# Twelve-head attention with adjacency bias, residual and layer norm over 128 graphs

A Trainium2 kernel in raw Bass, and a series of changes to it. Each change is traced through the code, then its result is given.

The kernel walks 128 graphs in 32 quads of four, two quads per loop trip, with `x_sb`, `adj_sb`, `qkT`, `v_sb` and `xb_sb` held twice by quad parity. The sync engine loads inputs and stores results; the tensor engine transposes, projects through hi/lo split products, scores and attends; the scalar engine evacuates PSUM and takes exponentials. The vector engine adds the adjacency bias, finds row maxima and masks, and normalises; gpsimd folds, scales probabilities and adds the output bias to the residual. Softmax work on the next graph and projections of the next quad are interleaved with the current graph. Hand-overs go by counted semaphores; in the quad loop the awaited values are, but for that of `b_loaded`, expressions in the trip, quad and graph index.

## The reference

~~~python
import numpy as np
import jax
import jax.numpy as jnp
def _softmax(x, axis=-1):
    return jax.nn.softmax(x, axis=axis)
def _gelu(x):
    return jax.nn.gelu(x, approximate=True)
def _silu(x):
    return jax.nn.silu(x)
def _sigmoid(x):
    return jax.nn.sigmoid(x)
def _layernorm(x, axis=-1, eps=1e-05):
    m = jnp.mean(x, axis=axis, keepdims=True)
    v = jnp.var(x, axis=axis, keepdims=True)
    return (x - m) / jnp.sqrt(v + eps)
def _scatter_add(tgt, idx, src, axis=0):
    return tgt.at[idx].add(src)
def _segment_sum(src, seg, n):
    return jax.ops.segment_sum(src, seg, n)
kernel_name = 'mk_adj_resnorm_d1_adj_r2_a13a8f'
def setup_inputs(seed: int=0):
    np.random.seed(seed)
    _w = jnp.asarray
    def _rec_inputs():
        import jax
        import jax.numpy as jnp
        _gk = jax.random.key(seed)
        x = -0.0001538 + 1 * jax.random.normal(jax.random.fold_in(_gk, 1), (128, 128, 384), jnp.float32)
        _a = jax.random.bernoulli(jax.random.fold_in(_gk, 2), 0.0625, (128, 128, 128))
        _a = jnp.logical_or(_a, jnp.swapaxes(_a, -1, -2))
        _a = jnp.logical_or(_a, jnp.eye(128, dtype=bool))
        _af = _a.astype(jnp.float32)
        _af = _af * jax.random.uniform(jax.random.fold_in(_gk, 3), (128, 128, 128), jnp.float32, 0.05, 4.42607)
        adj = _af
        return (x, adj)
    x, adj = _rec_inputs()
    def _L0_gnn_setup():
        import jax, jax.numpy as jnp
        import numpy as np
        NUM_HEADS = 12
        HIDDEN = 384
        HEAD = HIDDEN // NUM_HEADS
        SCALE = HIDDEN ** (-0.5)
        key = jax.random.key(seed)
        ks = jax.random.split(key, 8)
        B, N = (16, 256)
        std = HIDDEN ** (-0.5)
        return {'x': jax.random.normal(ks[0], (B, N, HIDDEN), dtype=jnp.float32), 'encoding_bias': jax.random.normal(ks[1], (B, N, N), dtype=jnp.float32), 'Wq': jax.random.normal(ks[2], (HIDDEN, HIDDEN), dtype=jnp.float32) * std, 'Wk': jax.random.normal(ks[3], (HIDDEN, HIDDEN), dtype=jnp.float32) * std, 'Wv': jax.random.normal(ks[4], (HIDDEN, HIDDEN), dtype=jnp.float32) * std, 'bv': jax.random.normal(ks[5], (HIDDEN,), dtype=jnp.float32) * 0.01, 'Wo': jax.random.normal(ks[6], (HIDDEN, HIDDEN), dtype=jnp.float32) * std, 'bo': jax.random.normal(ks[7], (HIDDEN,), dtype=jnp.float32) * 0.01}
    _L0_gnn_all = _L0_gnn_setup()
    _L0_gnn_in = {k: v for k, v in _L0_gnn_all.items() if k in ('Wq', 'Wk', 'Wv', 'bv', 'Wo', 'bo')}
    del _L0_gnn_all
    return {'x': x, 'adj': adj, 'L0_gnn_Wq': _L0_gnn_in['Wq'], 'L0_gnn_Wk': _L0_gnn_in['Wk'], 'L0_gnn_Wv': _L0_gnn_in['Wv'], 'L0_gnn_bv': _L0_gnn_in['bv'], 'L0_gnn_Wo': _L0_gnn_in['Wo'], 'L0_gnn_bo': _L0_gnn_in['bo']}
def reference(x, adj, L0_gnn_Wq, L0_gnn_Wk, L0_gnn_Wv, L0_gnn_bv, L0_gnn_Wo, L0_gnn_bo):
    import jax
    import jax.numpy as jnp
    def _L0_gnn_ref(x, encoding_bias, Wq, Wk, Wv, bv, Wo, bo):
        import jax, jax.numpy as jnp
        import numpy as np
        NUM_HEADS = 12
        HIDDEN = 384
        HEAD = HIDDEN // NUM_HEADS
        SCALE = HIDDEN ** (-0.5)
        B, N, _ = x.shape
        q = (x @ Wq.T).reshape(B, N, NUM_HEADS, HEAD)
        k = (x @ Wk.T).reshape(B, N, NUM_HEADS, HEAD)
        v = (x @ Wv.T + bv).reshape(B, N, NUM_HEADS, HEAD)
        a = jnp.einsum('bnhd,bmhd->bhnm', q, k) * SCALE + encoding_bias[:, None, :, :]
        pad_mask = jnp.all(a == 0, axis=-1)
        a = jnp.where(pad_mask[..., None], -jnp.inf, a)
        a = jax.nn.softmax(a, axis=-1)
        a = jnp.nan_to_num(a)
        o = jnp.einsum('bhnm,bmhd->bnhd', a, v).reshape(B, N, HIDDEN)
        return o @ Wo.T + bo
    x = _layernorm(x + _L0_gnn_ref(x, adj, L0_gnn_Wq, L0_gnn_Wk, L0_gnn_Wv, L0_gnn_bv, L0_gnn_Wo, L0_gnn_bo), axis=-1)
    return x
_drawn_inputs = setup_inputs
def setup_inputs(seed=0):
    import zlib
    import numpy as np
    out = dict(_drawn_inputs(seed))
    spreads = {}
    factors = {'L0_gnn_bv': 5.273, 'L0_gnn_bo': 5.82}
    for name, (base, spread) in spreads.items():
        noise = np.random.default_rng([zlib.crc32(name.encode()), seed]).standard_normal(out[name].shape)
        drawn = base * np.exp(spread * noise) if base else spread * noise
        out[name] = jnp.asarray(drawn.astype(out[name].dtype))
    for name, factor in factors.items():
        out[name] = (out[name] * factor).astype(out[name].dtype)
    return out
~~~

## The kernel

This version passes the check below.

~~~python
import concourse.bass as bass
from concourse import mybir
from contextlib import ExitStack
BATCH, N, HIDDEN, HEADS = 128, 128, 384, 12
HEAD = HIDDEN // HEADS
P = 128
CHUNKS = HIDDEN // P
ROWS = P // HEAD
QUAD = 4
QUADS = BATCH // QUAD
TOK = QUAD * N
QK = 2 * CHUNKS
HALF = HEADS // 2
SCALE = float(HIDDEN) ** -0.5
EPS = 1e-5
BIG = 3.0e38
LN_STEPS = 4
MASK_STEPS = 6
def attention_kernel(nc, x, adj, wq_t, wk_t, wv_t, wo_t, bv, bo, out):
    f32 = mybir.dt.float32
    f32r = mybir.dt.float32r
    ACT = mybir.ActivationFunctionType
    ALU = mybir.AluOpType
    AX = mybir.AxisListType
    ctx = ExitStack()
    with ctx:
        def sb(name, shape, dt=f32):
            return ctx.enter_context(nc.sbuf_tensor(name, shape, dt))
        def bank(name):
            return ctx.enter_context(nc.psum_tensor(name, [P, 512], f32))
        def sem(name):
            return ctx.enter_context(nc.semaphore(name))
        x_sb = [sb(f"x_sb{p}", [P, QUAD, HIDDEN]) for p in range(2)]
        xb_sb = [sb(f"xb_sb{p}", [P, QUAD, HIDDEN]) for p in range(2)]
        adj_sb = [sb(f"adj_sb{p}", [P, QUAD, N]) for p in range(2)]
        xT_hi = sb("xT_hi", [P, CHUNKS, TOK], f32r)
        xT_lo = sb("xT_lo", [P, CHUNKS, TOK], f32r)
        qkT = [sb(f"qkT{p}", [P, QK, TOK]) for p in range(2)]
        v_sb = [sb(f"v_sb{p}", [P, QUAD, HIDDEN]) for p in range(2)]
        neg_a = [sb(f"neg_a{p}", [P, HEADS, N]) for p in range(2)]
        neg_max = [sb(f"neg_max{p}", [P, HEADS]) for p in range(2)]
        row_sum = [sb(f"row_sum{p}", [P, HEADS]) for p in range(2)]
        probs = [sb(f"probs{p}", [P, HEADS, N]) for p in range(2)]
        fold = sb("fold", [P, HEADS, N // 2])
        neg_sum = sb("neg_sum", [P, HEADS])
        live = sb("live", [P, HEADS])
        inv_sum = sb("inv_sum", [P, HEADS])
        row_scale = sb("row_scale", [P, HEADS])
        pT = sb("pT", [P, HEADS, N])
        oT_hi = sb("oT_hi", [P, CHUNKS, N], f32r)
        oT_lo = sb("oT_lo", [P, CHUNKS, N], f32r)
        y_sb = sb("y_sb", [P, HIDDEN])
        stats = sb("stats", [P, 6])
        mean_var = sb("mean_var", [P, 2])
        var_eps = sb("var_eps", [P, 1])
        minus_half = sb("minus_half", [P, 1])
        inv_std = sb("inv_std", [P, 1])
        out_sb = sb("out_sb", [P, QUAD, HIDDEN])
        w_raw = sb("w_raw", [P, CHUNKS, 4 * HIDDEN])
        w_hi = sb("w_hi", [P, CHUNKS, 4 * HIDDEN], f32r)
        w_lo = sb("w_lo", [P, CHUNKS, 4 * HIDDEN], f32r)
        bv_sb = sb("bv_sb", [P, HIDDEN])
        bo_sb = sb("bo_sb", [P, HIDDEN])
        ident = sb("ident", [P, P])
        score_bank = [bank(f"score_bank{i}") for i in range(2)]
        pT_bank = [bank(f"pT_bank{i}") for i in range(2)]
        proj_bank = [bank(f"proj_bank{i}") for i in range(2)]
        oT_bank = bank("oT_bank")
        y_bank = bank("y_bank")
        w_loaded, b_loaded = sem("w_loaded"), sem("b_loaded")
        x_loaded = [sem(f"x_loaded{p}") for p in range(2)]
        adj_loaded = [sem(f"adj_loaded{p}") for p in range(2)]
        out_stored = [sem(f"out_stored{b}") for b in range(QUAD)]
        ident_steps = sem("ident_steps")
        w_prep, w_steps = sem("w_prep"), sem("w_steps")
        xT_psum = sem("xT_psum")
        xT_hi_done = sem("xT_hi_done")
        xT_lo_done = sem("xT_lo_done")
        qk_psum = sem("qk_psum")
        qk_done = sem("qk_done")
        v_psum = sem("v_psum")
        v_done = sem("v_done")
        scores_psum = sem("scores_psum")
        neg_a_done = sem("neg_a_done")
        exp_done = sem("exp_done")
        fold_done = sem("fold_done")
        mask_steps = sem("mask_steps")
        scale_done = sem("scale_done")
        probs_done = sem("probs_done")
        pT_psum = sem("pT_psum")
        pT_done = sem("pT_done")
        oT_psum = sem("oT_psum")
        oT_hi_done = sem("oT_hi_done")
        oT_lo_done = sem("oT_lo_done")
        y_psum = sem("y_psum")
        ln_steps = sem("ln_steps")
        inv_std_done = sem("inv_std_done")
        out_done = sem("out_done")
        xb_done = sem("xb_done")
        block = ctx.enter_context(nc.Block())
        def ahead(j, p, n):
            return j + (p + n) // 2, (p + n) % 2
        def next_graph(j, p, b):
            return (j, p, b + 1) if b + 1 < QUAD else (*ahead(j, p, 1), 0)
        def over_quads(eng, quad):
            with eng.Fori(0, QUADS // 2 - 1) as j:
                for p in range(2):
                    quad(j, p, True, True)
            for p in range(2):
                quad(QUADS // 2 - 1, p, p == 0, False)
        @block.sync
        def _(sp):
            for b in range(QUAD):
                sp.sem_inc(out_stored[b], 16)
            def load_x(graph, p):
                sp.dma_start(x_sb[p][:, :, :], x[bass.ds(graph, QUAD), :, :]
                             .rearrange("b n f -> n b f")).then_inc(x_loaded[p], 16)
            def load_adj(graph, p):
                sp.dma_start(adj_sb[p][:, :, :], adj[bass.ds(graph, QUAD), :, :]
                             .rearrange("b n m -> n b m")).then_inc(adj_loaded[p], 16)
            load_x(0, 0)
            for i, w in enumerate((wq_t, wk_t, wv_t, wo_t)):
                sp.dma_start(w_raw[:, :, i * HIDDEN:(i + 1) * HIDDEN],
                             w.rearrange("(c p) o -> p c o", p=P)).then_inc(w_loaded, 16)
            load_x(QUAD, 1)
            load_adj(0, 0)
            for vec, tile in ((bv, bv_sb), (bo, bo_sb)):
                sp.dma_start(tile[:, :], vec.rearrange("(a f) -> a f", a=1).broadcast_to([P, HIDDEN]))\
                  .then_inc(b_loaded, 16)
            def quad(j, p, has_next, has_after):
                q = 2 * j + p
                for value in (q + 1, *(QUAD * q + n for n in range(2 * QUAD + 1)), 16 * q + 1):
                    sp.compute_val(value)
                if has_after:
                    sp.wait_ge(xT_psum, QUAD * q + QUAD)
                    sp.wait_ge(xb_done, q + 1)
                    load_x(QUAD * q + 2 * QUAD, p)
                if has_next:
                    sp.wait_ge(neg_a_done, 16 * q + 1)
                    load_adj(QUAD * q + QUAD, 1 - p)
                for b in range(QUAD):
                    sp.wait_ge(out_done, QUAD * q + b + 1)
                    sp.dma_start(out[bass.ds(QUAD * q + b, 1), :, :].rearrange("b n f -> n (b f)"),
                                 out_sb[:, b, :]).then_inc(out_stored[b], 16)
            over_quads(sp, quad)
            for b in range(QUAD):
                sp.wait_ge(out_stored[b], 16 * (QUADS + 1))
        @block.tensor
        def _(pe):
            def split_product(dst, stat_hi, stat_lo, mov_hi, mov_lo):
                for c in range(CHUNKS):
                    nc.tensor.matmul(dst, stat_hi(c), mov_hi(c), start=(c == 0), stop=False)
                    nc.tensor.matmul(dst, stat_hi(c), mov_lo(c), start=False, stop=False)
                    last = nc.tensor.matmul(dst, stat_lo(c), mov_hi(c), start=False, stop=(c == CHUNKS - 1))
                return last
            def transpose_x(j, p, b):
                q = 2 * j + p
                if b == 0:
                    pe.wait_ge(x_loaded[p], 16 * (j + 1))
                if b >= 2:
                    pe.wait_ge(xT_lo_done, QUAD * q + b - 1)
                elif not (isinstance(q, int) and q == 0):
                    pe.wait_ge(v_done, QUAD * q + b - 1)
                for c in range(CHUNKS):
                    last = nc.tensor.transpose(proj_bank[b % 2][:, c * P:(c + 1) * P],
                                               x_sb[p][:, b, c * P:(c + 1) * P], ident[:, :])
                last.then_inc(xT_psum, 1)
            def project_qk(j, p, k):
                q = 2 * j + p
                if k == 0:
                    pe.wait_ge(xT_lo_done, QUAD * q + QUAD)
                if k in (2, 4):
                    pe.wait_ge(qk_done, QK * q + k)
                elif k in (3, 5):
                    pe.wait_ge(v_done, QUAD * q + (k - 1) // 2)
                split_product(proj_bank[QK_BANK[k]][:, :],
                              lambda c: w_hi[:, c, k * P:(k + 1) * P], lambda c: w_lo[:, c, k * P:(k + 1) * P],
                              lambda c: xT_hi[:, c, :], lambda c: xT_lo[:, c, :]).then_inc(qk_psum, 1)
            def project_v(j, p, b):
                q = 2 * j + p
                pe.wait_ge(qk_done, QK * q + (1, 3, 5, 6)[b])
                tok = slice(b * N, (b + 1) * N)
                split_product(proj_bank[V_BANK[b]][:, 0:HIDDEN],
                              lambda c: xT_hi[:, c, tok], lambda c: xT_lo[:, c, tok],
                              lambda c: w_hi[:, c, 2 * HIDDEN:3 * HIDDEN],
                              lambda c: w_lo[:, c, 2 * HIDDEN:3 * HIDDEN]).then_inc(v_psum, 1)
            def scores(j, p, b, pair):
                t = QUAD * (2 * j + p) + b
                if b == 0 and pair == 0:
                    pe.wait_ge(qk_done, QK * (2 * j + p) + QK)
                if pair == 1 or not (isinstance(t, int) and t == 0):
                    pe.wait_ge(neg_a_done, 4 * t + 2 * pair)
                tok = slice(b * N, (b + 1) * N)
                for c in range(CHUNKS):
                    for r in range(2):
                        row = slice(HEAD * (2 * pair + r), HEAD * (2 * pair + r + 1))
                        last = nc.tensor.matmul(score_bank[r][:, c * N:(c + 1) * N], qkT[p][row, c, tok],
                                                qkT[p][row, CHUNKS + c, tok], start=True, stop=True)
                        if c == CHUNKS - 1:
                            last.then_inc(scores_psum, 1)
            def transpose_probs(j, p, b, pair):
                t = QUAD * (2 * j + p) + b
                pe.wait_ge(probs_done, 2 * t + pair + 1)
                for r in range(2):
                    trio = 2 * pair + r
                    if pair == 1:
                        pe.wait_ge(pT_done, 4 * t + r + 1)
                    for c in range(CHUNKS):
                        last = nc.tensor.transpose(pT_bank[r][:, c * N:(c + 1) * N],
                                                   probs[b % 2][:, 3 * trio + c, :], ident[:, :])
                    last.then_inc(pT_psum, 1)
            def attend(j, p, b):
                t = QUAD * (2 * j + p) + b
                if b == 0:
                    pe.wait_ge(v_done, t + QUAD)
                pe.wait_ge(pT_done, 4 * t + 4)
                for c in range(CHUNKS):
                    for r in range(ROWS):
                        h = ROWS * c + r
                        last = nc.tensor.matmul(oT_bank[HEAD * r:HEAD * (r + 1), c * N:(c + 1) * N],
                                                v_sb[p][:, b, HEAD * h:HEAD * (h + 1)],
                                                pT[:, CHUNKS * r + c, :], start=True, stop=True)
                last.then_inc(oT_psum, 1)
            def project_out(j, p, b):
                t = QUAD * (2 * j + p) + b
                pe.wait_ge(oT_lo_done, t + 1)
                split_product(y_bank[:, 0:HIDDEN],
                              lambda c: oT_hi[:, c, :], lambda c: oT_lo[:, c, :],
                              lambda c: w_hi[:, c, 3 * HIDDEN:4 * HIDDEN],
                              lambda c: w_lo[:, c, 3 * HIDDEN:4 * HIDDEN]).then_inc(y_psum, 1)
            def graph(j, p, b, has_next, has_after):
                nxt, aft = ahead(j, p, 1), ahead(j, p, 2)
                more = b + 1 < QUAD or has_next
                if more:
                    scores(*next_graph(j, p, b), 0)
                if has_next:
                    if b < 2:
                        project_qk(*nxt, 2 * b)
                    if b == 3:
                        project_v(*nxt, 2)
                transpose_probs(j, p, b, 0)
                if more:
                    scores(*next_graph(j, p, b), 1)
                transpose_probs(j, p, b, 1)
                if has_next:
                    if b < 2:
                        project_qk(*nxt, 2 * b + 1)
                    if b == 2:
                        project_qk(*nxt, 4)
                    if b == 3:
                        project_v(*nxt, 3)
                attend(j, p, b)
                if has_next:
                    if b < 2:
                        project_v(*nxt, b)
                    if b == 2:
                        project_qk(*nxt, 5)
                if has_after and b == 3:
                    transpose_x(*aft, 0)
                    transpose_x(*aft, 1)
                project_out(j, p, b)
                if has_after and b == 3:
                    transpose_x(*aft, 2)
                    transpose_x(*aft, 3)
            def quad(j, p, has_next, has_after):
                for b in range(QUAD):
                    graph(j, p, b, has_next, has_after)
            pe.wait_ge(ident_steps, 2)
            for b in range(QUAD):
                transpose_x(0, 0, b)
            pe.wait_ge(w_steps, 1)
            for k, b in ((0, None), (1, 0), (2, None), (3, 1), (4, None), (5, 2)):
                project_qk(0, 0, k)
                if b is not None:
                    project_v(0, 0, b)
            project_v(0, 0, 3)
            for b in range(QUAD):
                transpose_x(0, 1, b)
            scores(0, 0, 0, 0)
            scores(0, 0, 0, 1)
            over_quads(pe, quad)
        @block.scalar
        def _(act):
            def keep_xT_hi(j, p, b):
                act.wait_ge(xT_psum, QUAD * (2 * j + p) + b + 1)
                nc.scalar.activation(xT_hi[:, :, b * N:(b + 1) * N],
                                     proj_bank[b % 2][:, 0:HIDDEN].rearrange("p (c n) -> p c n", c=CHUNKS),
                                     ACT.Copy).then_inc(xT_hi_done, 1)
            def keep_qk(j, p, k):
                act.wait_ge(qk_psum, QK * (2 * j + p) + k + 1)
                nc.scalar.activation(qkT[p][:, k, :], proj_bank[QK_BANK[k]][:, :], ACT.Copy)\
                    .then_inc(qk_done, 1)
            def exp_trio(j, p, b, trio):
                act.wait_ge(neg_a_done, 4 * (QUAD * (2 * j + p) + b) + trio + 1)
                for u in range(CHUNKS * trio, CHUNKS * (trio + 1)):
                    last = nc.scalar.activation(probs[b % 2][:, u, :], neg_a[b % 2][:, u, :], ACT.Exp,
                                                bias=neg_max[b % 2][:, u:u + 1], scale=-1.0,
                                                accum_out=row_sum[b % 2][:, u:u + 1])
                last.then_inc(exp_done, 1)
            def keep_pT(j, p, b, trio):
                act.wait_ge(pT_psum, 4 * (QUAD * (2 * j + p) + b) + trio + 1)
                nc.scalar.activation(pT[:, CHUNKS * trio:CHUNKS * (trio + 1), :],
                                     pT_bank[trio % 2][:, 0:HIDDEN].rearrange("p (c n) -> p c n", c=CHUNKS),
                                     ACT.Copy).then_inc(pT_done, 1)
            def keep_oT_hi(j, p, b):
                act.wait_ge(oT_psum, QUAD * (2 * j + p) + b + 1)
                nc.scalar.activation(oT_hi[:, :, :],
                                     oT_bank[:, 0:HIDDEN].rearrange("p (c n) -> p c n", c=CHUNKS),
                                     ACT.Copy).then_inc(oT_hi_done, 1)
            def graph(j, p, b, has_next, has_after):
                nxt, aft = ahead(j, p, 1), ahead(j, p, 2)
                more = b + 1 < QUAD or has_next
                if more:
                    exp_trio(*next_graph(j, p, b), 0)
                if has_next and b < 2:
                    keep_qk(*nxt, 2 * b)
                keep_pT(j, p, b, 0)
                keep_pT(j, p, b, 1)
                if more:
                    exp_trio(*next_graph(j, p, b), 1)
                keep_pT(j, p, b, 2)
                keep_pT(j, p, b, 3)
                if more:
                    exp_trio(*next_graph(j, p, b), 2)
                if has_next and b < 3:
                    keep_qk(*nxt, (1, 3, 4)[b])
                if more:
                    exp_trio(*next_graph(j, p, b), 3)
                keep_oT_hi(j, p, b)
                if has_next and b == 2:
                    keep_qk(*nxt, 5)
                if has_after and b == 3:
                    for bb in range(QUAD):
                        keep_xT_hi(*aft, bb)
            def quad(j, p, has_next, has_after):
                for b in range(QUAD):
                    graph(j, p, b, has_next, has_after)
            for b in range(QUAD):
                keep_xT_hi(0, 0, b)
            for k in range(QK):
                keep_qk(0, 0, k)
            for b in range(QUAD):
                keep_xT_hi(0, 1, b)
            for trio in range(4):
                exp_trio(0, 0, 0, trio)
            over_quads(act, quad)
        @block.vector
        def _(dve):
            def wait_alone(semaphore, count):
                dve.compute_val(count)
                dve.wait_ge(b_loaded, 32)
                dve.wait_ge(semaphore, count)
            def keep_xT_lo(j, p, b):
                dve.wait_ge(xT_hi_done, QUAD * (2 * j + p) + b + 1)
                tok = slice(b * N, (b + 1) * N)
                nc.vector.tensor_tensor(xT_lo[:, :, tok],
                                        proj_bank[b % 2][:, 0:HIDDEN].rearrange("p (c n) -> p c n", c=CHUNKS),
                                        xT_hi[:, :, tok].bitcast(f32), ALU.subtract).then_inc(xT_lo_done, 1)
            def keep_v(j, p, b):
                dve.wait_ge(v_psum, QUAD * (2 * j + p) + b + 1)
                nc.vector.tensor_tensor(v_sb[p][:, b, :], proj_bank[V_BANK[b]][:, 0:HIDDEN], bv_sb[:, :],
                                        ALU.add).then_inc(v_done, 1)
            def bias_trio(j, p, b, trio):
                if b == 0 and trio == 0:
                    dve.wait_ge(adj_loaded[p], 16 * (j + 1))
                wait_alone(scores_psum, 4 * (QUAD * (2 * j + p) + b) + trio + 1)
                for c in range(CHUNKS):
                    u = CHUNKS * trio + c
                    last = nc.vector.tensor_tensor_reduce(
                        out=neg_a[b % 2][:, u, :], in0=score_bank[trio % 2][:, c * N:(c + 1) * N],
                        in1=adj_sb[p][:, b, :], scale=-1.0, scalar=BIG, op0=ALU.add, op1=ALU.min,
                        accum_out=neg_max[b % 2][:, u:u + 1])
                last.then_inc(neg_a_done, 1)
            def mask_sum(j, p, b, half):
                u = slice(HALF * half, HALF * (half + 1))
                dve.wait_ge(fold_done, 2 * (QUAD * (2 * j + p) + b) + half + 1)
                nc.vector.tensor_reduce(neg_sum[:, u], fold[:, u, :], AX.X, ALU.add).then_inc(mask_steps, 1)
            def mask_reciprocal(j, p, b, half):
                u = slice(HALF * half, HALF * (half + 1))
                dve.wait_ge(exp_done, 4 * (QUAD * (2 * j + p) + b) + 2 * half + 2)
                nc.vector.reciprocal(inv_sum[:, u], row_sum[b % 2][:, u]).then_inc(mask_steps, 1)
            def mask_live(j, p, b, half):
                u = slice(HALF * half, HALF * (half + 1))
                dve.wait_ge(mask_steps, MASK_STEPS * (QUAD * (2 * j + p) + b) + 3 * half + 1)
                nc.vector.tensor_tensor(live[:, u], neg_max[b % 2][:, u], neg_sum[:, u],
                                        ALU.logical_or).then_inc(mask_steps, 1)
            def mask_scale(j, p, b, half):
                u = slice(HALF * half, HALF * (half + 1))
                dve.wait_ge(mask_steps, MASK_STEPS * (QUAD * (2 * j + p) + b) + 3 * half + 3)
                nc.vector.tensor_tensor(row_scale[:, u], live[:, u], inv_sum[:, u], ALU.mult)\
                    .then_inc(scale_done, 1)
            def mask_half(j, p, b, half):
                for step in (mask_sum, mask_reciprocal, mask_live, mask_scale):
                    step(j, p, b, half)
            def keep_oT_lo(j, p, b):
                dve.wait_ge(oT_hi_done, QUAD * (2 * j + p) + b + 1)
                nc.vector.tensor_tensor(oT_lo[:, :, :],
                                        oT_bank[:, 0:HIDDEN].rearrange("p (c n) -> p c n", c=CHUNKS),
                                        oT_hi[:, :, :].bitcast(f32), ALU.subtract).then_inc(oT_lo_done, 1)
            def residual(j, p, b):
                if b == 0:
                    dve.wait_ge(xb_done, 2 * j + p + 1)
                dve.wait_ge(y_psum, QUAD * (2 * j + p) + b + 1)
                nc.vector.tensor_tensor(y_sb[:, :], y_bank[:, 0:HIDDEN], xb_sb[p][:, b, :], ALU.add)\
                    .then_inc(ln_steps, 1)
            def statistics(j, p, b):
                dve.wait_ge(ln_steps, LN_STEPS * (QUAD * (2 * j + p) + b) + 1)
                nc.vector.bn_stats(stats[:, :], y_sb[:, :]).then_inc(ln_steps, 1)
            def mean_variance(j, p, b):
                wait_alone(ln_steps, LN_STEPS * (QUAD * (2 * j + p) + b) + 2)
                nc.vector.bn_aggr(mean_var[:, :], stats[:, :]).then_inc(ln_steps, 1)
            def add_eps(j, p, b):
                dve.wait_ge(ln_steps, LN_STEPS * (QUAD * (2 * j + p) + b) + 3)
                nc.vector.tensor_scalar(var_eps[:, :], mean_var[:, 1:2], EPS, None, ALU.add)\
                    .then_inc(ln_steps, 1)
            def normalise(j, p, b):
                t = QUAD * (2 * j + p) + b
                dve.wait_ge(inv_std_done, t + 1)
                dve.wait_ge(out_stored[b], 16 * (2 * j + p) + 16)
                nc.vector.tensor_scalar(out_sb[:, b, :], y_sb[:, :], mean_var[:, 0:1], inv_std[:, 0:1],
                                        ALU.subtract, ALU.mult).then_inc(out_done, 1)
            def graph(j, p, b, has_next, has_after):
                nxt, aft = ahead(j, p, 1), ahead(j, p, 2)
                more = b + 1 < QUAD or has_next
                if more:
                    bias_trio(*next_graph(j, p, b), 0)
                    bias_trio(*next_graph(j, p, b), 1)
                if has_next and b == 3:
                    keep_v(*nxt, 2)
                if more:
                    bias_trio(*next_graph(j, p, b), 2)
                    bias_trio(*next_graph(j, p, b), 3)
                    mask_half(*next_graph(j, p, b), 0)
                if has_next and b == 3:
                    keep_v(*nxt, 3)
                keep_oT_lo(j, p, b)
                if has_next and b < 2:
                    keep_v(*nxt, b)
                if has_after and b == 3:
                    keep_xT_lo(*aft, 0)
                    keep_xT_lo(*aft, 1)
                for norm_step, mask_step in ((residual, mask_sum), (statistics, mask_reciprocal),
                                             (mean_variance, mask_live), (add_eps, mask_scale)):
                    norm_step(j, p, b)
                    if more:
                        mask_step(*next_graph(j, p, b), 1)
                normalise(j, p, b)
                if has_after and b == 3:
                    keep_xT_lo(*aft, 2)
                    keep_xT_lo(*aft, 3)
            def quad(j, p, has_next, has_after):
                for b in range(QUAD):
                    graph(j, p, b, has_next, has_after)
            for b in range(QUAD):
                keep_xT_lo(0, 0, b)
            dve.wait_ge(w_loaded, 64)
            nc.vector.tensor_scalar(w_raw[:, :, 0:HIDDEN], w_raw[:, :, 0:HIDDEN], SCALE, None,
                                    ALU.mult).then_inc(w_prep, 1)
            dve.wait_ge(w_prep, 1)
            nc.vector.tensor_copy(w_hi[:, :, :], w_raw[:, :, :]).then_inc(w_prep, 1)
            dve.wait_ge(w_prep, 2)
            nc.vector.tensor_tensor(w_lo[:, :, :], w_raw[:, :, :], w_hi[:, :, :].bitcast(f32),
                                    ALU.subtract).then_inc(w_steps, 1)
            dve.wait_ge(b_loaded, 32)
            for b in range(QUAD):
                keep_v(0, 0, b)
            for b in range(QUAD):
                keep_xT_lo(0, 1, b)
            for trio in range(4):
                bias_trio(0, 0, 0, trio)
            for half in range(2):
                mask_half(0, 0, 0, half)
            over_quads(dve, quad)
        @block.gpsimd
        def _(pool):
            def add_bo(j, p):
                pool.wait_ge(x_loaded[p], 16 * (j + 1))
                for b in range(QUAD):
                    last = nc.gpsimd.tensor_tensor(xb_sb[p][:, b, :], x_sb[p][:, b, :], bo_sb[:, :], ALU.add)
                last.then_inc(xb_done, 1)
            def fold_half(j, p, b, half):
                u = slice(HALF * half, HALF * (half + 1))
                pool.wait_ge(neg_a_done, 4 * (QUAD * (2 * j + p) + b) + 2 * half + 2)
                nc.gpsimd.tensor_tensor(fold[:, u, :], neg_a[b % 2][:, u, 0:N // 2],
                                        neg_a[b % 2][:, u, N // 2:N], ALU.add).then_inc(fold_done, 1)
            def scale_half(j, p, b, half):
                u = slice(HALF * half, HALF * (half + 1))
                pool.wait_ge(scale_done, 2 * (QUAD * (2 * j + p) + b) + half + 1)
                nc.gpsimd.tensor_tensor(probs[b % 2][:, u, :], probs[b % 2][:, u, :],
                                        row_scale[:, u].unsqueeze(2).broadcast_to([P, HALF, N]),
                                        ALU.mult).then_inc(probs_done, 1)
            def inverse_std(j, p, b):
                pool.wait_ge(ln_steps, LN_STEPS * (QUAD * (2 * j + p) + b) + 4)
                nc.gpsimd.tensor_tensor(inv_std[:, :], var_eps[:, :], minus_half[:, :], ALU.pow)\
                    .then_inc(inv_std_done, 1)
            def quad(j, p, has_next, has_after):
                for b in range(QUAD):
                    more = b + 1 < QUAD or has_next
                    if more:
                        g = next_graph(j, p, b)
                        fold_half(*g, 0)
                        fold_half(*g, 1)
                        scale_half(*g, 0)
                    inverse_std(j, p, b)
                    if more:
                        scale_half(*g, 1)
                    if has_next and b == 0:
                        add_bo(*ahead(j, p, 1))
            nc.gpsimd.memset(ident[:, :], 0.0).then_inc(ident_steps, 1)
            pool.wait_ge(ident_steps, 1)
            nc.gpsimd.affine_select(out=ident[:, :], in_=ident[:, :], compare_op=ALU.not_equal, fill=1.0,
                                    base=0, pattern=[[-1, P]], channel_multiplier=1).then_inc(ident_steps, 1)
            nc.gpsimd.memset(minus_half[:, :], -0.5).then_inc(ident_steps, 1)
            pool.wait_ge(ident_steps, 3)
            pool.wait_ge(b_loaded, 32)
            add_bo(0, 0)
            for half in range(2):
                fold_half(0, 0, 0, half)
            for half in range(2):
                scale_half(0, 0, 0, half)
            over_quads(pool, quad)
QK_BANK = (0, 1, 1, 0, 0, 1)
V_BANK = (0, 1, 0, 1)
_OUT = "out_dram"
def kernel(x, adj, L0_gnn_Wq, L0_gnn_Wk, L0_gnn_Wv, L0_gnn_bv, L0_gnn_Wo, L0_gnn_bo):
    import numpy as np
    import concourse.bacc as bacc
    from concourse.bass_utils import run_bass_kernel_spmd
    arrays = {
        "x_dram": np.ascontiguousarray(x), "adj_dram": np.ascontiguousarray(adj),
        "wq_t_dram": np.ascontiguousarray(np.asarray(L0_gnn_Wq).T),
        "wk_t_dram": np.ascontiguousarray(np.asarray(L0_gnn_Wk).T),
        "wv_t_dram": np.ascontiguousarray(np.asarray(L0_gnn_Wv).T),
        "wo_t_dram": np.ascontiguousarray(np.asarray(L0_gnn_Wo).T),
        "bv_dram": np.ascontiguousarray(L0_gnn_bv), "bo_dram": np.ascontiguousarray(L0_gnn_bo),
    }
    nc = bacc.Bacc("TRN2", target_bir_lowering=False, num_devices=1)
    args = [nc.dram_tensor(name, a.shape, mybir.dt.from_np(a.dtype), kind="ExternalInput").ap()
            for name, a in arrays.items()]
    out = nc.dram_tensor(_OUT, (BATCH, N, HIDDEN), mybir.dt.float32, kind="ExternalOutput").ap()
    attention_kernel(nc, *args, out)
    r = run_bass_kernel_spmd(nc, [arrays], core_ids=[0])
    return r.results[0][_OUT]
~~~

## The check

Each version is built for the chip and then run in the instruction-level simulator with its race detector on. The run must end, and the outputs must be finite and agree with the reference within bounds. A version can fail by a data race (a PSUM bank conflict among them), a semaphore race, a deadlock, NaN or inf, wrong values, a read of memory that it has not written, or a refusal by the build. The simulator fills memory that was never written with NaN and refuses most reads of bytes that still belong to an earlier tile.

## Change 1, to the kernel above

~~~diff
--- before.py
+++ after.py
@@ -133,7 +133,7 @@
                     sp.compute_val(value)
                 if has_after:
                     sp.wait_ge(xT_psum, QUAD * q + QUAD)
-                    sp.wait_ge(xb_done, q + 1)
+                    sp.wait_ge(xb_done, QUAD * q + QUAD)
                     load_x(QUAD * q + 2 * QUAD, p)
                 if has_next:
                     sp.wait_ge(neg_a_done, 16 * q + 1)
@@ -169,18 +169,19 @@
                 q = 2 * j + p
                 if k == 0:
                     pe.wait_ge(xT_lo_done, QUAD * q + QUAD)
-                if k in (2, 4):
-                    pe.wait_ge(qk_done, QK * q + k)
-                elif k in (3, 5):
-                    pe.wait_ge(v_done, QUAD * q + (k - 1) // 2)
-                split_product(proj_bank[QK_BANK[k]][:, :],
+                if k >= 2:
+                    pe.wait_ge(qk_done, QK * q + k - 1)
+                split_product(proj_bank[k % 2][:, :],
                               lambda c: w_hi[:, c, k * P:(k + 1) * P], lambda c: w_lo[:, c, k * P:(k + 1) * P],
                               lambda c: xT_hi[:, c, :], lambda c: xT_lo[:, c, :]).then_inc(qk_psum, 1)
             def project_v(j, p, b):
                 q = 2 * j + p
-                pe.wait_ge(qk_done, QK * q + (1, 3, 5, 6)[b])
+                if b < 2:
+                    pe.wait_ge(qk_done, QK * q + QK - 1 + b)
+                else:
+                    pe.wait_ge(v_done, QUAD * q + b - 1)
                 tok = slice(b * N, (b + 1) * N)
-                split_product(proj_bank[V_BANK[b]][:, 0:HIDDEN],
+                split_product(proj_bank[b % 2][:, 0:HIDDEN],
                               lambda c: xT_hi[:, c, tok], lambda c: xT_lo[:, c, tok],
                               lambda c: w_hi[:, c, 2 * HIDDEN:3 * HIDDEN],
                               lambda c: w_lo[:, c, 2 * HIDDEN:3 * HIDDEN]).then_inc(v_psum, 1)
@@ -343,6 +344,8 @@
                 keep_xT_hi(0, 1, b)
             for trio in range(4):
                 exp_trio(0, 0, 0, trio)
+            for trio in range(2):
+                exp_trio(0, 0, 1, trio)
             over_quads(act, quad)
         @block.vector
         def _(dve):
@@ -358,7 +361,7 @@
                                         xT_hi[:, :, tok].bitcast(f32), ALU.subtract).then_inc(xT_lo_done, 1)
             def keep_v(j, p, b):
                 dve.wait_ge(v_psum, QUAD * (2 * j + p) + b + 1)
-                nc.vector.tensor_tensor(v_sb[p][:, b, :], proj_bank[V_BANK[b]][:, 0:HIDDEN], bv_sb[:, :],
+                nc.vector.tensor_tensor(v_sb[p][:, b, :], proj_bank[b % 2][:, 0:HIDDEN], bv_sb[:, :],
                                         ALU.add).then_inc(v_done, 1)
             def bias_trio(j, p, b, trio):
                 if b == 0 and trio == 0:
@@ -398,8 +401,7 @@
                                         oT_bank[:, 0:HIDDEN].rearrange("p (c n) -> p c n", c=CHUNKS),
                                         oT_hi[:, :, :].bitcast(f32), ALU.subtract).then_inc(oT_lo_done, 1)
             def residual(j, p, b):
-                if b == 0:
-                    dve.wait_ge(xb_done, 2 * j + p + 1)
+                dve.wait_ge(xb_done, QUAD * (2 * j + p) + b + 1)
                 dve.wait_ge(y_psum, QUAD * (2 * j + p) + b + 1)
                 nc.vector.tensor_tensor(y_sb[:, :], y_bank[:, 0:HIDDEN], xb_sb[p][:, b, :], ALU.add)\
                     .then_inc(ln_steps, 1)
~~~

The change re-counts the waits on `xb_done` per graph, picks the `proj_bank` entry by `k % 2` in `project_qk` and by `b % 2` in `project_v` and `keep_v`, gives the two projections new waits, and adds two `exp_trio` calls to the scalar prologue. Two things are to be checked: whether the increments that `add_bo` posts reach every awaited `xb_done` count, and whether each `qk_done` count awaited in `project_v` can be reached from projections already issued.

`add_bo` posts once per quad, by `last.then_inc(xb_done, 1)` after its loop over four graphs. `residual` now asks for 3 in graph 2 of quad 0. The third `add_bo` needs `x_loaded[0]` at 32, and the `load_x` that supplies it stands behind `sp.wait_ge(xb_done, QUAD * q + QUAD)`, which asks for 4. That circle is a real fault, but `residual` belongs to the main loop, and the compute engines stop in the prologue.

The tensor prologue issues `project_qk` for k = 0 and 1, then `project_v(0, 0, 0)`, which awaits `qk_done` at `QK * q + QK - 1 + b` = 5. Only `keep_qk` raises `qk_done`. Its calls for k = 0 and 1 bring the count to 2, and its call for k = 2 awaits `qk_psum` at 3.

That third `qk_psum` increment belongs to `project_qk(0, 0, 2)`, which stands behind the blocked `project_v`. The vector engine waits in `keep_v(0, 0, 0)` for `v_psum` at 1, and the added `exp_trio` calls stand behind the blocked `keep_qk`. The circle is closed.

Verdict: it deadlocks.

Result: the version deadlocked.

~~~text
DeadlockException: Deadlock detected!
simulate(): machine quiescent with 65 timeline(s) still parked — deadlock:
  core 0 I-1757: parked on SemWait { wait: SyncWait { sync_type: semaphore, id: 116, ant_name: Some("qk_psum"), wait_mode: sem_ge_imm, wait_value: Some(3), wait_reg: None }, receive_overhead_ns: 8 }
  core 0 I-1759: parked on DeviceAcquire { device: Engine { engine: Activation, component: WAIT_STAGE }, role: OTHER, parts: DeviceParts { mask: 65535, mode: 0 } }
  core 0 I-1761: parked on DeviceAcquire { device: Engine { engine: Activation, component: WAIT_STAGE }, role: OTHER, parts: DeviceParts { mask: 65535, mode: 0 } }
  core 0 I-1763: parked on DeviceAcquire { device: Engine { engine: Activation, component: WAIT_STAGE }, role: OTHER, parts: DeviceParts { mask: 65535, mode: 0 } }
[cut]
~~~

## Change 2, to the kernel above

~~~diff
--- before.py
+++ after.py
@@ -129,14 +129,14 @@
                   .then_inc(b_loaded, 16)
             def quad(j, p, has_next, has_after):
                 q = 2 * j + p
-                for value in (q + 1, *(QUAD * q + n for n in range(2 * QUAD + 1)), 16 * q + 1):
+                for value in (q + 1, *(QUAD * q + n for n in range(2 * QUAD + 1)), 16 * q):
                     sp.compute_val(value)
                 if has_after:
                     sp.wait_ge(xT_psum, QUAD * q + QUAD)
                     sp.wait_ge(xb_done, q + 1)
                     load_x(QUAD * q + 2 * QUAD, p)
                 if has_next:
-                    sp.wait_ge(neg_a_done, 16 * q + 1)
+                    sp.wait_ge(neg_a_done, 16 * q)
                     load_adj(QUAD * q + QUAD, 1 - p)
                 for b in range(QUAD):
                     sp.wait_ge(out_done, QUAD * q + b + 1)
~~~

The change lowers by one the `neg_a_done` count that the sync engine awaits before `load_adj`, and lowers the matching value in the `compute_val` list. Two things are to be checked: whether every `bias_trio` read of `adj_sb[1 - p]` has finished once `neg_a_done` reaches `16 * q`, and whether the wait is sound in the first quad, where its count is zero.

`bias_trio` raises `neg_a_done` once per trio, so 4 per graph and 16 per quad. Quad q - 1 brings it to 16 * q, and that quad is the previous reader of `adj_sb[1 - p]`. The increment hangs on the third `tensor_tensor_reduce` of a trio. The Trainium skill, page "PSUM — Partial Sum Buffer", states that VectorE's queue is strict FIFO and that an update attached to an engine instruction fires on its completion. At 16 * q every read by quad q - 1 is therefore over, and the next reader, quad q + 1, stands behind its own `adj_loaded` wait.

In quad 0 the wait asks for 0 and passes at once. `load_adj(4, 1)` is then the first write of `adj_sb[1]`: the prologue's `load_adj(0, 0)` filled `adj_sb[0]`, and quad 0 reads only `adj_sb[0]`. Nothing earlier needs ordering. The load takes `adj_loaded[1]` from 0 to 16, which is the count `16 * (j + 1)` that quad 1 awaits with j = 0.

Verdict: it passes the check.

Result: the version passed the check.

## Change 3, on top of change 2

~~~diff
--- before.py
+++ after.py
@@ -136,7 +136,7 @@
                     sp.wait_ge(xb_done, q + 1)
                     load_x(QUAD * q + 2 * QUAD, p)
                 if has_next:
-                    sp.wait_ge(neg_a_done, 16 * q)
+                    sp.wait_ge(neg_a_done, 16 * q + 1)
                     load_adj(QUAD * q + QUAD, 1 - p)
                 for b in range(QUAD):
                     sp.wait_ge(out_done, QUAD * q + b + 1)
~~~

The change makes the sync engine await `neg_a_done` at `16 * q + 1` before `load_adj`, while the `compute_val` list keeps `16 * q`. Two things are to be checked: whether the wait compares against the right count when that value is absent from the list, and whether `neg_a_done` reaches `16 * q + 1` without needing the load that the wait holds back.

The wait is handed its own expression, `16 * q + 1`, with `q = 2 * j + p`. The list calls `sp.compute_val(value)` and keeps nothing that the wait names. `pool.wait_ge(x_loaded[p], 16 * (j + 1))` passes a loop expression straight to a wait in the same way. In the unrolled tail j is the Python integer 15, so quad 30 awaits the plain number 481. The entry `16 * q` is a value evaluated beside the wait, and the comparison is against `16 * q + 1`.

Increment 16 * q + 1 comes from trio 0 of the first graph of quad q, which reads `adj_sb[p]`. For quad 0 that buffer is filled by `load_adj(0, 0)` in the sync prologue, and the vector prologue posts 4. For later quads its load was issued one quad earlier, and the vector engine runs this trio in `graph` with b = 3 of quad q - 1. The held load fills `adj_sb[1 - p]`, first read for increment 16 * q + 17. The wait needs nothing that it holds back, and it also covers the 16 trios of quad q - 1.

Verdict: it passes the check.

Result: the version passed the check.

## Change 4, on top of change 3

~~~diff
--- before.py
+++ after.py
@@ -122,15 +122,13 @@
             for i, w in enumerate((wq_t, wk_t, wv_t, wo_t)):
                 sp.dma_start(w_raw[:, :, i * HIDDEN:(i + 1) * HIDDEN],
                              w.rearrange("(c p) o -> p c o", p=P)).then_inc(w_loaded, 16)
-            load_x(QUAD, 1)
+            load_x(0, 1)
             load_adj(0, 0)
             for vec, tile in ((bv, bv_sb), (bo, bo_sb)):
                 sp.dma_start(tile[:, :], vec.rearrange("(a f) -> a f", a=1).broadcast_to([P, HIDDEN]))\
                   .then_inc(b_loaded, 16)
             def quad(j, p, has_next, has_after):
                 q = 2 * j + p
-                for value in (q + 1, *(QUAD * q + n for n in range(2 * QUAD + 1)), 16 * q):
-                    sp.compute_val(value)
                 if has_after:
                     sp.wait_ge(xT_psum, QUAD * q + QUAD)
                     sp.wait_ge(xb_done, q + 1)
~~~

The change makes the second prologue `load_x` start at graph 0 instead of `QUAD`, and deletes the loop of `compute_val` calls from the sync engine's `quad`. Two things are to be checked: whether the sync engine's waits and DMA offsets still take the right values without those calls, and whether `x_sb[1]` holds the graphs that the second quad's `transpose_x` and `add_bo` must read.

Each sync wait and offset carries its own expression: `sp.wait_ge(xb_done, q + 1)`, `load_x(QUAD * q + 2 * QUAD, p)`, `bass.ds(QUAD * q + b, 1)`. `pool.wait_ge(x_loaded[p], 16 * (j + 1))` shows the same direct use of a loop expression. The deleted loop bound its values to no name that a later line reads, so counts and addresses are unchanged and the first place holds.

`load_x(0, 1)` copies `x[0:4]` into `x_sb[1]`, the same four graphs that `load_x(0, 0)` put in `x_sb[0]`. It still raises `x_loaded[1]` to 16, so quad 1's `transpose_x` and `add_bo` proceed. The next loads, issued in quads 0 and 1, start at graphs 8 and 12, so x for graphs 4 to 7 is loaded nowhere.

Quad 1 therefore projects and adds the residual from graphs 0 to 3, while `load_adj(4, 1)` brings the adjacency of graphs 4 to 7 and the stores go to `out[4]` to `out[7]`. Four of the 128 output graphs are computed from the wrong x.

Verdict: it gives wrong values.

Result: the version gave wrong values.

~~~text
output 0 (128, 128, 384): relative error 2.495e-01 (under 2e-2 is asked for); farthest at (5, 96, 193): -3.2212445735931396 for 3.7561678886413574
~~~
